# Finer split and re-timing of the Strassen operand sums, the last pair's chain timing, and the first units of the second pass

A Trainium2 kernel in Tile, reviewed for correctness before it was run.

## The reference

~~~python
import numpy as np
import jax
import jax.numpy as jnp
def _softmax(x, axis=-1):
    return jax.nn.softmax(x, axis=axis)
def _gelu(x):
    return jax.nn.gelu(x, approximate=True)
def _silu(x):
    return jax.nn.silu(x)
def _sigmoid(x):
    return jax.nn.sigmoid(x)
def _layernorm(x, axis=-1, eps=1e-05):
    m = jnp.mean(x, axis=axis, keepdims=True)
    v = jnp.var(x, axis=axis, keepdims=True)
    return (x - m) / jnp.sqrt(v + eps)
def _scatter_add(tgt, idx, src, axis=0):
    return tgt.at[idx].add(src)
def _segment_sum(src, seg, n):
    return jax.ops.segment_sum(src, seg, n)
kernel_name = 'mk_recurrent_d1_jaxref_r8_9c4b99'
def setup_inputs(seed: int=0):
    np.random.seed(seed)
    _w = jnp.asarray
    def _L0_attn_setup():
        import jax, jax.numpy as jnp
        import numpy as np
        N_STATE = 64
        SEQ_L = 512
        BATCH, HCH = (16, 64)
        DT_MIN, DT_MAX = (0.001, 0.1)
        def _make_DPLR_HiPPO(N):
            P = np.sqrt(1 + 2 * np.arange(N))
            A = P[:, None] * P[None, :]
            A = np.tril(A) - np.diag(np.arange(N))
            nhippo = -A
            p = 0.5 * np.sqrt(2 * np.arange(1, N + 1) + 1.0)
            q = 2 * p
            S = nhippo + p[:, None] * q[None, :]
            Lambda, V = np.linalg.eig(S)
            Vc = V.conj().T
            p_t = Vc @ p
            q_t = Vc @ q.conj()
            return (Lambda, p_t, q_t, Vc)
        def _ri(z):
            return np.stack([z.real, z.imag], axis=-1).astype(np.float32)
        def _cplx(x_ri):
            return x_ri[..., 0] + 1j * x_ri[..., 1]
        def _s4_kernel(Lambda, p, q, B, Ct, step, L):
            Omega = jnp.exp(-2j * jnp.pi * (jnp.arange(L) / L))
            g = 2.0 / step * ((1.0 - Omega) / (1.0 + Omega))
            c = 2.0 / (1.0 + Omega)
            denom = g[:, None] - Lambda[None, :]
            cauchy = lambda v: (v[None, :] / denom).sum(-1)
            k00 = cauchy(Ct.conj() * B)
            k01 = cauchy(Ct.conj() * p)
            k10 = cauchy(q.conj() * B)
            k11 = cauchy(q.conj() * p)
            at_roots = c * (k00 - k01 * (1.0 / (1.0 + k11)) * k10)
            return jnp.fft.ifft(at_roots, L).real
        key = jax.random.key(seed)
        k_u, k_ct, k_b, k_d, k_ls = jax.random.split(key, 5)
        Lambda, p, q, Vc = _make_DPLR_HiPPO(N_STATE)
        u = jax.random.normal(k_u, (BATCH, HCH, SEQ_L), dtype=jnp.float32)
        Ct_ri = jax.random.normal(k_ct, (1, N_STATE, 2), dtype=jnp.float32) / np.sqrt(N_STATE)
        Bp = jax.random.normal(k_b, (N_STATE, 1), dtype=jnp.float32) / np.sqrt(N_STATE)
        D = jax.random.uniform(k_d, (1,), dtype=jnp.float32)
        log_step = jax.random.uniform(k_ls, (1,), dtype=jnp.float32, minval=np.log(DT_MIN), maxval=np.log(DT_MAX))
        return {'u': u, 'Lambda_ri': jnp.asarray(_ri(Lambda)), 'p_ri': jnp.asarray(_ri(p)), 'q_ri': jnp.asarray(_ri(q)), 'Vc_ri': jnp.asarray(_ri(Vc)), 'Ct_ri': Ct_ri, 'Bp': Bp, 'D': D, 'log_step': log_step}
    _L0_attn_in = _L0_attn_setup()
    def _L0_ffn_setup():
        import jax, jax.numpy as jnp
        import numpy as np
        DIM = 512
        HID = 1376
        R = 16
        SCALING = 32.0 / 16.0
        def _lora_linear(x, w, a, b):
            base = jnp.einsum('bsd,od->bso', x, w)
            low = jnp.einsum('bsr,or->bso', jnp.einsum('bsd,rd->bsr', x, a), b)
            return base + low * SCALING
        key = jax.random.key(seed)
        ks = jax.random.split(key, 10)
        s_in = 1.0 / np.sqrt(DIM)
        s_hid = 1.0 / np.sqrt(HID)
        return {'x': jax.random.normal(ks[0], (4, 256, DIM), jnp.float32), 'w1': jax.random.normal(ks[1], (HID, DIM), jnp.float32) * s_in, 'w3': jax.random.normal(ks[2], (HID, DIM), jnp.float32) * s_in, 'w2': jax.random.normal(ks[3], (DIM, HID), jnp.float32) * s_hid, 'lora_A1': jax.random.normal(ks[4], (R, DIM), jnp.float32) * s_in, 'lora_B1': jax.random.normal(ks[5], (HID, R), jnp.float32) * 0.02, 'lora_A3': jax.random.normal(ks[6], (R, DIM), jnp.float32) * s_in, 'lora_B3': jax.random.normal(ks[7], (HID, R), jnp.float32) * 0.02, 'lora_A2': jax.random.normal(ks[8], (R, HID), jnp.float32) * s_hid, 'lora_B2': jax.random.normal(ks[9], (DIM, R), jnp.float32) * 0.02}
    _L0_ffn_in = _L0_ffn_setup()
    _d = {'L0_attn_u': _L0_attn_in['u'], 'L0_attn_Lambda_ri': _L0_attn_in['Lambda_ri'], 'L0_attn_p_ri': _L0_attn_in['p_ri'], 'L0_attn_q_ri': _L0_attn_in['q_ri'], 'L0_attn_Vc_ri': _L0_attn_in['Vc_ri'], 'L0_attn_Ct_ri': _L0_attn_in['Ct_ri'], 'L0_attn_Bp': _L0_attn_in['Bp'], 'L0_attn_D': _L0_attn_in['D'], 'L0_attn_log_step': _L0_attn_in['log_step'], 'L0_ffn_w1': _L0_ffn_in['w1'], 'L0_ffn_w3': _L0_ffn_in['w3'], 'L0_ffn_w2': _L0_ffn_in['w2'], 'L0_ffn_lora_A1': _L0_ffn_in['lora_A1'], 'L0_ffn_lora_B1': _L0_ffn_in['lora_B1'], 'L0_ffn_lora_A3': _L0_ffn_in['lora_A3'], 'L0_ffn_lora_B3': _L0_ffn_in['lora_B3'], 'L0_ffn_lora_A2': _L0_ffn_in['lora_A2'], 'L0_ffn_lora_B2': _L0_ffn_in['lora_B2']}
    _x0 = _d['L0_attn_u']
    _d['L0_attn_u'] = jax.random.normal(jax.random.fold_in(jax.random.key(seed), 1), (2, 1024, 512), dtype=_x0.dtype)
    del _x0
    return _d
def reference(L0_attn_u, L0_attn_Lambda_ri, L0_attn_p_ri, L0_attn_q_ri, L0_attn_Vc_ri, L0_attn_Ct_ri, L0_attn_Bp, L0_attn_D, L0_attn_log_step, L0_ffn_w1, L0_ffn_w3, L0_ffn_w2, L0_ffn_lora_A1, L0_ffn_lora_B1, L0_ffn_lora_A3, L0_ffn_lora_B3, L0_ffn_lora_A2, L0_ffn_lora_B2):
    def _L0_attn_ref(u, Lambda_ri, p_ri, q_ri, Vc_ri, Ct_ri, Bp, D, log_step):
        import jax, jax.numpy as jnp
        import numpy as np
        N_STATE = 64
        SEQ_L = 512
        BATCH, HCH = (16, 64)
        DT_MIN, DT_MAX = (0.001, 0.1)
        def _make_DPLR_HiPPO(N):
            P = np.sqrt(1 + 2 * np.arange(N))
            A = P[:, None] * P[None, :]
            A = np.tril(A) - np.diag(np.arange(N))
            nhippo = -A
            p = 0.5 * np.sqrt(2 * np.arange(1, N + 1) + 1.0)
            q = 2 * p
            S = nhippo + p[:, None] * q[None, :]
            Lambda, V = np.linalg.eig(S)
            Vc = V.conj().T
            p_t = Vc @ p
            q_t = Vc @ q.conj()
            return (Lambda, p_t, q_t, Vc)
        def _ri(z):
            return np.stack([z.real, z.imag], axis=-1).astype(np.float32)
        def _cplx(x_ri):
            return x_ri[..., 0] + 1j * x_ri[..., 1]
        def _s4_kernel(Lambda, p, q, B, Ct, step, L):
            Omega = jnp.exp(-2j * jnp.pi * (jnp.arange(L) / L))
            g = 2.0 / step * ((1.0 - Omega) / (1.0 + Omega))
            c = 2.0 / (1.0 + Omega)
            denom = g[:, None] - Lambda[None, :]
            cauchy = lambda v: (v[None, :] / denom).sum(-1)
            k00 = cauchy(Ct.conj() * B)
            k01 = cauchy(Ct.conj() * p)
            k10 = cauchy(q.conj() * B)
            k11 = cauchy(q.conj() * p)
            at_roots = c * (k00 - k01 * (1.0 / (1.0 + k11)) * k10)
            return jnp.fft.ifft(at_roots, L).real
        L = u.shape[-1]
        Lambda = _cplx(Lambda_ri)
        p = _cplx(p_ri)
        q = _cplx(q_ri)
        Vc = _cplx(Vc_ri)
        Ct = _cplx(Ct_ri).reshape(-1)
        B = (Vc @ Bp.astype(Vc.dtype)).reshape(-1)
        step = jnp.exp(log_step)[0]
        K = _s4_kernel(Lambda, p, q, B, Ct, step, L).astype(u.dtype)
        n = 2 * L
        y = jnp.fft.irfft(jnp.fft.rfft(u, n=n) * jnp.fft.rfft(K, n=n), n=n)[..., :L]
        return y + D[0] * u
    def _L0_ffn_ref(x, w1, w3, w2, lora_A1, lora_B1, lora_A3, lora_B3, lora_A2, lora_B2):
        import jax, jax.numpy as jnp
        import numpy as np
        DIM = 512
        HID = 1376
        R = 16
        SCALING = 32.0 / 16.0
        def _lora_linear(x, w, a, b):
            base = jnp.einsum('bsd,od->bso', x, w)
            low = jnp.einsum('bsr,or->bso', jnp.einsum('bsd,rd->bsr', x, a), b)
            return base + low * SCALING
        h1 = _lora_linear(x, w1, lora_A1, lora_B1)
        h3 = _lora_linear(x, w3, lora_A3, lora_B3)
        g = jax.nn.silu(h1) * h3
        return _lora_linear(g, w2, lora_A2, lora_B2)
    x = L0_attn_u
    xn = _layernorm(x, axis=-1)
    s = _L0_attn_ref(xn, L0_attn_Lambda_ri, L0_attn_p_ri, L0_attn_q_ri, L0_attn_Vc_ri, L0_attn_Ct_ri, L0_attn_Bp, L0_attn_D, L0_attn_log_step)
    g = _silu(_L0_ffn_ref(xn, L0_ffn_w1, L0_ffn_w3, L0_ffn_w2, L0_ffn_lora_A1, L0_ffn_lora_B1, L0_ffn_lora_A3, L0_ffn_lora_B3, L0_ffn_lora_A2, L0_ffn_lora_B2))
    x = x + s * g
    return x
_drawn_inputs = setup_inputs
def setup_inputs(seed=0):
    import zlib
    import numpy as np
    out = dict(_drawn_inputs(seed))
    spreads = {}
    factors = {'L0_attn_Lambda_ri': 8.0,
     'L0_attn_p_ri': 8.0,
     'L0_attn_q_ri': 8.0,
     'L0_attn_Vc_ri': 8.0,
     'L0_attn_Ct_ri': 8.0,
     'L0_attn_Bp': 8.0,
     'L0_ffn_lora_A1': 3.743,
     'L0_ffn_lora_B1': 3.766,
     'L0_ffn_lora_A3': 2.892,
     'L0_ffn_lora_B3': 2.887,
     'L0_ffn_lora_A2': 2.92,
     'L0_ffn_lora_B2': 2.964}
    for name, (base, spread) in spreads.items():
        noise = np.random.default_rng([zlib.crc32(name.encode()), seed]).standard_normal(out[name].shape)
        drawn = base * np.exp(spread * noise) if base else spread * noise
        out[name] = jnp.asarray(drawn.astype(out[name].dtype))
    for name, factor in factors.items():
        out[name] = (out[name] * factor).astype(out[name].dtype)
    return out
~~~

## The kernel before

This version passed the check below.

Parts that the change does not touch are left out, as marked.

~~~python
import heapq
import itertools
import math
from collections import deque
from contextlib import ExitStack
import concourse.bass as bass
import concourse.tile as tile
from concourse import mybir
from concourse.masks import make_identity, make_upper_triangular
from concourse._compat import with_exitstack
F32 = mybir.dt.float32
I32 = mybir.dt.int32
AF = mybir.ActivationFunctionType
ALU = mybir.AluOpType
P = 128
DIM = 512
NDC = DIM // P
NST = 64
HID = 1376
NHC = (HID + P - 1) // P
R = 16
LORA_SCALE = 32.0 / 16.0
EPS = 1e-5
TB = 512
NTT = TB // P
NPAIR = NHC // 2
LAST = 2 * NPAIR
LASTR = HID - LAST * P
HALF = DIM // 2
JW = 2 * P
LSPLIT = 6 * P
A_AT = {1: 0, 2: 1, 3: 6, 4: 2, 5: 3, 6: 4, 7: 5}
B_AT = {1: 0, 2: 1, 3: 2, 4: 6, 5: 3, 6: 4, 7: 5}
PLACES = ((1, 0), (6, 3), (2, 4), (7, 5), (5, 6), (3, 9), (4, 13))
SOON = ((1, 0), (6, 3), (2, 4), (7, 5), (5, 6), (3, 9), (4, 11))
def newton_rsqrt(nc, pool, v, shape):
    y = pool.tile(shape, F32, tag="rs_y", name="rs_y")
    t = pool.tile(shape, F32, tag="rs_t", name="rs_t")
# ... lines 39 to 46 left out
def exp_neg(nc, pool, x, times):
    magic = 1.5 * 2.0**23
    n = pool.tile([P, 1], F32, tag="ex_n", name="ex_n")
    nx = pool.tile([P, 1], F32, tag="ex_x", name="ex_x")
    r = pool.tile([P, 1], F32, tag="ex_r", name="ex_r")
    p = pool.tile([P, 1], F32, tag="ex_p", name="ex_p")
    two_n = pool.tile([P, 1], I32, tag="ex_2n", name="ex_2n")
# ... lines 54 to 74 left out
    out = pool.tile([P, 1], F32, tag="ex_out", name="ex_out")
# ... lines 76 to 101 left out
):
    nc = tc.nc
    NB = x.shape[0] // TB
    NSB = NB // 2
    NJ = TB // JW
# ... lines 107 to 111 left out
    const = ctx.enter_context(tc.tile_pool(name="const", bufs=1))
    dram = ctx.enter_context(
        tc.tile_pool(name="dram", bufs=1, space=bass.MemoryType.DRAM)
    )
    small = ctx.enter_context(tc.tile_pool(name="small", bufs=2))
    psum = ctx.enter_context(
        tc.tile_pool(name="psum", bufs=1, space=bass.MemoryType.PSUM)
    )
    banks = {"x": 2, "y": 2, "w": 2, "aux": 2}
    def bank(tag):
        return psum.tile([P, 512], F32, tag=tag, name=tag, bufs=banks[tag])
    def aux():
        return bank("aux")
    g_dram = dram.tile([NSB * NJ, P, NHC, 2, JW], F32, name="g_dram")
    b12_dram = dram.tile([P, NSB, 2, TB], F32, name="b12_dram")
    i12_dram = dram.tile([P, 3, TB], F32, name="i12_dram")
    UNITS, HOLD = 2 * NSB * NJ, NSB * NJ
    o_dram = dram.tile([HOLD, 2, P, DIM], F32, name="o_dram")
    ident = const.tile([P, P], F32, name="ident")
    tri = const.tile([P, P], F32, name="tri")
    conv = const.tile([P, DIM + P], F32, name="conv")
    xpool = ctx.enter_context(tc.tile_pool(name="xpool", bufs=1))
    wpool = ctx.enter_context(tc.tile_pool(name="wpool", bufs=2))
    xr = xpool.tile([P, 3, NSB, 2, TB], F32, name="xr")
    tin = ctx.enter_context(ExitStack())
    tinpool = tin.enter_context(tc.tile_pool(name="tinpool", bufs=1, side="right"))
    up = ctx.enter_context(ExitStack())
    upool = up.enter_context(tc.tile_pool(name="upool", bufs=1))
    xt = upool.tile([P, 4, NSB, 2, TB], F32, name="xt")
    t_in = {
        i: tinpool.tile([P, 7, TB], F32, name=f"t_in{i}") for i in (6, 7, 4)
    }
    b12 = [
        upool.tile([P, 2, TB], F32, tag=tag, name=f"b12_{sb}")
        for sb, tag in enumerate(("u3_one", "u3_three"))
    ]
    def value(tag="s"):
        return upool.tile([P, TB], F32, tag=tag, name=tag, bufs={"s": 10, "c": 4}[tag])
    events, now = [], [0.0]
    def at(place, what):
        heapq.heappush(events, (place, next(count), what))
    def after(delay, what):
        at(now[0] + delay, what)
    count = itertools.count()
# ... lines 156 to 164 left out
    def norm_tile(*blocks):
        mv = small.tile([P, len(blocks) * NTT, 2], F32, tag="mv", name="mv")
# ... lines 167 to 169 left out
    def norm_stats(b, tiles):
        for tt in tiles:
            stats = small.tile([P, 6], F32, tag="stats", name="stats")
            nc.vector.bn_stats(stats, x_in[b][tt])
            nc.vector.bn_aggr(norms[b][:, tt, :], stats)
    def act_sums(b, tt):
        if tt == 0:
            sums_of_x[b] = small.tile([P, 3, NTT], F32, tag="act_sums", name="act_sums")
# ... lines 178 to 180 left out
    def act_means(b):
        sums = sums_of_x[b]
        nc.gpsimd.tensor_scalar(sums[:, 1, :], sums[:, 0, :], -1.0 / DIM, None, mult)
        nc.gpsimd.tensor_scalar(norms[b][:, :, 0], sums[:, 0, :], 1.0 / DIM, None, mult)
    def act_squares(b, tt):
        one = slice(tt, tt + 1)
        nc.scalar.activation(
            value("c"),
            x_in[b][tt],
            AF.Square,
            bias=sums_of_x[b][:, 1, one],
            accum_out=sums_of_x[b][:, 2, one],
        )
    def act_variances(b):
        nc.gpsimd.tensor_scalar(
            norms[b][:, :, 1], sums_of_x[b][:, 2, :], 1.0 / DIM, None, mult
        )
    def norm_root(mv, *blocks):
        n = len(blocks) * NTT
        veps = small.tile([P, n], F32, tag="veps", name="veps")
        nc.vector.tensor_scalar(veps, mv[:, :, 1], EPS, None, add)
        rstd = newton_rsqrt(nc, small, veps, [P, n])
        shift = small.tile([P, n], F32, tag="shift", name="shift")
# ... lines 204 to 206 left out
    def normalize(b, on_act=(0, 2)):
        rstd, shift = norms[b]
        for tt, t in enumerate(x_in[b]):
            one = slice(tt, tt + 1)
            if tt in on_act:
                nc.scalar.activation(
                    t, t, AF.Identity, bias=shift[:, one], scale=rstd[:, one]
# ... lines 214 to 216 left out
    def transpose(b, tiles, tag="aux"):
        sb, low = divmod(b, 2)
        for tt in tiles:
            ps = bank(tag)
            for dc in range(NDC):
                nc.tensor.transpose(
                    ps[:, dc * P : (dc + 1) * P],
                    x_in[b][tt][:, dc * P : (dc + 1) * P],
                    ident,
                )
            at_ = slice(tt * P, (tt + 1) * P)
            halves = ps.rearrange("p (c k t) -> p c k t", c=2, k=2)
            if low == 0:
                nc.scalar.copy(xr[:, 0:2, sb, :, at_], halves)
            else:
                nc.scalar.copy(b12[sb][:, :, at_], halves[:, 0])
                nc.scalar.copy(xr[:, 2, sb, :, at_], halves[:, 1])
    def outer_token_sum(sb, name):
        b11, b21, b22 = (xr[:, i, sb] for i in range(3))
        t = [xt[:, i, sb] for i in range(4)]
        one, other = {
            1: (b12[sb], b11),
            2: (t[2], b11),
            3: (b22, b12[sb]),
            4: (b21, t[1]),
        }[name]
        nc.vector.tensor_tensor(t[name - 1], one, other, add if name == 2 else sub)
    def spill():
        for sb in range(NSB):
            nc.sync.dma_start(out=b12_dram[:, sb], in_=b12[sb])
        nc.sync.dma_start(out=i12_dram, in_=xr[:, :, 1, 0, :])
    def inner_token_sum(name, raw):
        src, lo, n = (xr, 0, 3) if raw else (xt, 3, 4)
        to = {i: t[:, lo : lo + n, :] for i, t in t_in.items()}
        b11, b21, b12_, b22 = (src[:, :, s, k, :] for s in range(2) for k in range(2))
        if name == 3:
            nc.vector.tensor_tensor(to[7], b22, b12_, sub)
        elif name == 2:
            nc.vector.tensor_tensor(to[6], to[7], b11, add)
        elif name == 4:
            nc.vector.tensor_tensor(to[4], b21, to[6], sub)
        else:
            nc.vector.tensor_tensor(b12_, b12_, b11, sub)
    def token_operand(i, j):
        n = B_AT[i]
        if j in t_in:
            return t_in[j][:, n, :]
        s, k = {1: (0, 0), 2: (0, 1), 5: (1, 0), 3: (1, 1)}[j]
        return (xr[:, n] if n < 3 else xt[:, n - 3])[:, s, k, :]
    lora = {}
    def lora_tiles():
        lora["d"] = const.tile([P, DIM], F32, tag="lo_d", name="lo_d")
        lora["h"] = const.tile([P, LSPLIT], F32, tag="lo_h", name="lo_h")
    def load_lora(srcs, queue, halves):
        for half in halves:
            lo, hi = ((0, LSPLIT), (LSPLIT, HID))[half]
            for i, (d, h) in enumerate(srcs):
                rows = slice(32 * (len(srcs) * half + i), 32 * (len(srcs) * half + i) + R)
                queue.dma_start(out=lora["d"][rows, :], in_=d)
                queue.dma_start(out=lora["h"][rows, : hi - lo], in_=h[:, lo:hi])
    def lora_factors(group, n, lo, width):
        half = int(lo >= LSPLIT)
        rows = slice(32 * (n * half + group), 32 * (n * half + group) + R)
        lo -= half * LSPLIT
        return lora["d"][rows, :], lora["h"][rows, lo : lo + width]
    def lora_product(ps, v, dc, lo, n, start=True):
        d, h = lora_factors(v, 2, lo, n)
        nc.tensor.matmul(
            ps,
            lhsT=d[:, dc * P : (dc + 1) * P],
            rhs=h,
            start=start,
            stop=True,
            skip_group_check=True,
        )
    def merge(to, ps):
        nc.vector.scalar_tensor_tensor(to, ps, LORA_SCALE, to, mult, add)
    def load_pair(c):
        w = wpool.tile([P, 8, 2, 2, P], F32, tag="w", name="w")
        for v, src in enumerate((w1T, w3T)):
            for half in range(2):
                slot = (1, 2, 0, 3)[2 * v + half]
                rows = src[half * HALF : (half + 1) * HALF, 2 * c * P : 2 * (c + 1) * P]
                nc.sync.dma_start(
                    out=w[:, slot].rearrange("p k m h -> p k (m h)"),
# ... lines 302 to 304 left out
    def merge_pair(c, w, half, tag="aux"):
        ps = [bank(tag), bank(tag)]
        for k in range(2):
            for v in range(2):
                n = slice(k * 2 * P, (k + 1) * 2 * P)
                lora_product(ps[v][:, n], v, 2 * half + k, 2 * c * P, 2 * P, k == 0)
        for v in range(2):
            to = w[:, (1, 2, 0, 3)[2 * v + half]].rearrange("p k m h -> p (k m h)")
            after(1.6 + v, lambda to=to, v=v: merge(to, ps[v]))
    def outer_weight_sums(w, names):
        a21, a11, a12, a22, s1, s2, s3, s4_ = (
            w[:, i].rearrange("p k m h -> p (k m h)") for i in range(8)
        )
        sums = {1: (s1, a21, a22, add), 2: (s2, a22, s3, sub), 3: (s3, a11, a21, sub)}
        sums[4] = (s4_, a12, s2, sub)
        for name in names:
            nc.vector.tensor_tensor(*sums[name])
    def inner_weight_sum(w, s, name):
        a11, a12, a21, a22 = (w[:, 1:, k, m, :] for m in range(2) for k in range(2))
        j = {1: 5, 2: 6, 3: 7, 4: 3}[name]
        s[j] = upool.tile([P, 7, P], F32, tag=f"s{j}", name=f"s{j}")
        first, second, op = {
            1: (a21, a22, add),
            2: (s.get(5), a11, sub),
            3: (a11, a21, sub),
            4: (a12, s.get(6), sub),
        }[name]
        nc.vector.tensor_tensor(s[j], first, second, op)
    def weight_operand(w, s, i, j):
        n = A_AT[i]
        if j in (1, 2, 4):
            k, m = {1: (0, 0), 2: (1, 0), 4: (1, 1)}[j]
            return w[:, 1 + n, k, m, :]
        return s[j][:, n, :]
    def load_last():
        both = const.tile([P, 2, 2 * NDC * LASTR], F32, tag="w2b", name="last")
        w, s = (
            both[:, i].rearrange("p (a b h) -> p a b h", a=n, h=LASTR)
            for i, n in enumerate((2, 4))
        )
        for v, src in enumerate((w1T, w3T)):
            nc.sync.dma_start(
                out=w[:, v], in_=src[:, LAST * P :].rearrange("(dc p) h -> p dc h", p=P)
            )
        return w, s
# ... lines 350 to 361 left out
    def last_sums(w, s):
        a11, a12, a21, a22 = (w[:, v, 2 * k : 2 * k + 2] for v in range(2) for k in range(2))
        nc.gpsimd.tensor_tensor(s[:, 2], a11, a21, sub)
        nc.gpsimd.tensor_tensor(s[:, 1], a22, s[:, 2], sub)
        nc.gpsimd.tensor_tensor(s[:, 0], a21, a22, add)
        nc.gpsimd.tensor_tensor(s[:, 3], a12, s[:, 1], sub)
    w2 = {}
    def load_w2():
        lora_tiles()
        load_lora(((b2T, a2),), nc.sync, (0, 1))
        w2["a"] = wpool.tile([P, 8, DIM], F32, tag="w", name="w2_a")
        w2["b"] = const.tile([P, 3, DIM], F32, tag="w2b", name="w2_b")
# ... lines 374 to 382 left out
    def merge_down(*chunks):
        made = []
        for fc in chunks:
            rows = P if fc < LAST else LASTR
            ps = aux()[:rows, :]
            d, h = lora_factors(0, 1, fc * P, rows)
            nc.tensor.matmul(ps, lhsT=h, rhs=d, start=True, stop=True)
            made.append((w2_chunk(fc), ps))
        for n, m in enumerate(made):
            after(1.6 + n, lambda m=m: merge(*m))
    s4 = {}
    def s4_tile(shape, name):
        return work.tile(shape, F32, name=name, bufs=1)
# ... lines 396 to 415 left out
    def s4_resolvent():
# ... lines 417 to 420 left out
        den = const.tile([P, DIM], F32, tag="lo_d", name="den")
# ... lines 422 to 537 left out
    def s4_matrix():
# ... lines 539 to 580 left out
        yield
    def product(ps, pairs, first):
        for i, (lhsT, rhs) in enumerate(pairs):
            nc.tensor.matmul(
# ... lines 585 to 591 left out
    class Chain:
        def __init__(self, pairs, rows, keep, got, late=0):
            self.pairs, self.rows, self.keep, self.got = pairs, rows, keep, got
            self.late = late
# ... lines 596 to 631 left out
    class Gate:
        def __init__(self, rows, chunk, sb):
            self.rows, self.chunk, self.sb, self.c = rows, chunk, sb, {}
        def put(self, o, c, src=None):
            if o < 20:
                after(1.4, lambda: self.silu(o, c, src))
            else:
                self.c[o] = c
                self.pair_up()
        def silu(self, o, c, src):
            nc.scalar.activation(c, c if src is None else src, AF.Silu)
            self.c[o] = c
# ... lines 644 to 650 left out
    def last_chain(ab, sb):
        a, gate = ab, Gate(LASTR, LAST, sb)
        def pairs(i):
            n = B_AT[i]
            b = xr[:, n, sb] if n < 3 else xt[:, n - 3, sb]
            return [(a[A_AT[i]][:, k, :], b[:, k, :]) for k in range(2)]
        def got(o, c):
            if o < 20:
                gate.put(o, value("c")[:LASTR, :], c)
            else:
                gate.put(o, c)
        return Chain(pairs, LASTR, lambda o: value(), got, 1)
    def pair_chains(c, w, s, order):
        st = {}
        def at(name, o):
            key, n = (name + "_one", o - 11) if o < 20 else (name + "_three", o - 21)
            if key not in st:
                st[key] = upool.tile(
                    [P, 2, TB], F32, tag=key, name=key, bufs=2 if key == "ua_three" else 1
                )
            return st[key][:, n, :]
        def plus(o, to, a, b):
            (nc.vector if o < 20 else nc.gpsimd).tensor_tensor(to, a, b, add)
        def chain(j):
            gate = (
                Gate(P, 2 * c + (j in (5, 4)), int(j in (5, 3))) if j in (2, 5, 3, 4) else None
            )
            early3 = j == 3 and order.index(3) < order.index(5)
            if early3:
                st["early3"] = (gate, {})
            def pairs(i):
                return [(weight_operand(w, s, i, j), token_operand(i, j))]
            def keep(o):
                if j == 1 or j == 7 and o > 20:
                    return at("ua" if j == 1 else "u3", o)
                return value()
            def got(o, m):
                ua = at("ua", o)
                if j == 1:
# ... lines 690 to 695 left out
                elif early3:
                    held = st["early3"][1]
                    held[o] = m
                    if o < 20:
                        held[o] = value("c")
                        nc.scalar.copy(held[o], m)
                else:
                    if j == 5:
                        plus(o, ua, ua, m)
                    t = value("c") if o < 20 else m
                    plus(o, t, ua if j in (2, 3) else at("u3", o), m)
                    gate.put(o, t)
                    if j == 5 and "early3" in st:
                        g3, held = st["early3"]
                        plus(o, held[o], held[o], ua)
                        g3.put(o, held[o])
            return Chain(pairs, P, keep, got)
        return [chain(j) for j in order]
    def conv_product(lhs, x01, sb, tok, tag):
        y, m_ps = bank(tag), bank("w")[:, :P]
        x0, x1, x2, x3 = (lhs[i][:, sb, k, tok] for i in range(2) for k in range(2))
        k = [conv[:, n * P : (n + 1) * P] for n in range(5)]
        def mul(to, x_, by, start=False):
            nc.tensor.matmul(
                to, lhsT=x_, rhs=by, start=start, stop=True, skip_group_check=True
            )
        mul(m_ps, x01[:, sb, tok], k[2], True)
        m = work.tile([P, P], F32, tag="m", name="m", bufs=3)
        nc.scalar.copy(m, m_ps)
        mul(y[:, : 2 * P], x0, conv[:, : 2 * P], True)
        mul(y[:, 2 * P :], x2, conv[:, : 2 * P])
        mul(y[:, 3 * P :], x0, k[3])
# ... lines 728 to 730 left out
        return y, m
    def add_chain(n, ch, places=PLACES):
        made = []
        def step(i):
            if not made:
                made.append(ch())
            made[0].step(i)
        for i, p in places:
            at(7 * n + p, lambda i=i: step(i))
    x_in = {0: load_x(0)}
    warm = const.tile([P, 1], F32, name="warm")
# ... lines 742 to 748 left out
    x_in[1] = load_x(1)
    make_upper_triangular(nc, tri, 1.0, diag=True)
    w_last, s_last = load_last()
    w_pair, s_pair = {0: load_pair(0)}, {c: {} for c in range(NPAIR)}
    x_in[2], x_in[3] = load_x(2), load_x(3)
    w_pair[1] = load_pair(1)
    def keep_warm(ps, n, first=False):
        for i in range(n):
            nc.tensor.matmul(
                ps[:, i % 4 * P : (i % 4 + 1) * P],
                lhsT=ident,
                rhs=ident,
                start=first and i == 0,
                stop=True,
                skip_group_check=True,
            )
    primed = bank("w"), bank("w")
    for ps in primed:
        keep_warm(ps, 12, True)
    ps_last = lora_last()
    mv = norm_tile(0)
# ... lines 770 to 783 left out
    ab_last = last_operands(w_last, s_last)
    def pair_chain(c, n):
        def make():
            if c not in pairs_made:
# ... lines 788 to 790 left out
    pairs_made, orders = {}, {}
    for c in range(NPAIR):
        orders[c] = (1, 2, 6, 7, 5, 3, 4)
    orders[0] = (1, 2, 3, 6, 7, 5, 4)
    orders[NPAIR - 1] = (1, 2, 6, 7, 4, 5, 3)
    soon = dict(SOON)
    add_chain(
        0,
        lambda: last_chain(ab_last, 0),
        ((1, -11), (2, -8), (7, -2), (6, 1.6), (5, 5.6), (3, 8.6), (4, 11.6)),
    )
    add_chain(
        0,
        pair_chain(0, 0),
        ((1, -4), (2, -1.8), (7, 3.6), (6, 4.6), (5, 7.6), (3, 10.6), (4, 13.6)),
    )
    add_chain(0, pair_chain(0, 1), ((1, 12.5), (2, 14.1), (6, 15), (7, 16), (5, 19), (3, 22.5), (4, 24.5)))
    add_chain(3, lambda: last_chain(ab_last, 1), SOON)
    for n in range(2, 7):
        add_chain(n + 2, pair_chain(0, n), SOON if n < 6 else PLACES)
    for c in range(1, NPAIR):
        for n in range(7):
            hurry = (c, n) in ((NPAIR - 2, 6), (NPAIR - 1, 4))
            add_chain(2 + 7 * c + n, pair_chain(c, n), SOON if hurry else PLACES)
    at(-10, lambda: normalize(1))
    at(-9.9, lambda: last_sums(w_last, s_last))
    at(-9, lambda: merge_pair(0, w_pair[0], 0))
    at(-3.8, lambda: merge_pair(0, w_pair[0], 1))
    for i in range(2):
        at(-6 + i, lambda i=i: transpose(1, range(2 * i, 2 * i + 2), "y"))
    for n, name in enumerate((3, 2, 1)):
        at((-2.3, -1.5, -1)[n], lambda name=name: outer_token_sum(0, name))
        at(-0.6 + 0.3 * n, lambda name=name: outer_weight_sums(w_pair[0], (name,)))
    at(0.4, lambda: outer_token_sum(0, 4))
    at(0.8, lambda: outer_weight_sums(w_pair[0], (4,)))
    for tt in range(NTT):
        at(-6 + 0.8 * tt, lambda tt=tt: norm_stats(2, (tt,)))
        at(-1.4 + 0.1 * tt, lambda tt=tt: act_sums(3, tt))
        at(-0.3 + 0.1 * tt, lambda tt=tt: act_squares(3, tt))
    at(-0.9, lambda: act_means(3))
    at(0.2, lambda: act_variances(3))
    at(6.9, lambda: norm_root(mv_late, 2, 3))
    at(7.3, lambda: normalize(2))
    at(7.4, lambda: normalize(3, (0,)))
    for n, place in enumerate((12.1, 12.8, 13.7, 14.4)):
        b, i = divmod(n, 2)
        at(place, lambda b=b, i=i: transpose(2 + b, range(2 * i, 2 * i + 2)))
    for name, when in ((3, 15.7), (2, 15.9), (1, 17.3), (4, 18.4)):
        at(when, lambda name=name: outer_token_sum(1, name))
    at(19.4, spill)
    for name, when in ((1, 12.7), (2, 13.4), (4, 14), (3, 33.3)):
        at(when, lambda name=name: inner_weight_sum(w_pair[0], s_pair[0], name))
    for name, raw, when in (
        (3, True, 20.3),
        (3, False, 21.5),
        (2, True, 23.4),
        (2, False, 25.4),
        (1, True, 35.6),
        (1, False, 38.2),
        (4, True, 40.6),
        (4, False, 43),
    ):
        at(when, lambda name=name, raw=raw: inner_token_sum(name, raw))
    for c in range(NPAIR):
        t0 = 14 + 49 * c
        def ready(j):
            n = orders[c].index(j)
            return 7 * (n + (2 if c == 0 and n > 1 else 0)) + (0 if c == 0 else t0) + 13.3
        if c + 1 < NPAIR:
            nx = c + 1
            def step(what, *args, nx=nx):
                return lambda: what(nx, w_pair[nx], *args)
            if c > 0:
                at(t0 + 7.5, lambda nx=nx: w_pair.update({nx: load_pair(nx)}))
            t1 = t0 + (24 if c == 0 else 16)
            for half in range(2):
                at(5.7 + 3.2 * half if c == 0 else t1 + 5 * half, step(merge_pair, half))
            for n, name in enumerate((3, 2, 1, 4)):
                at(
                    14.5 + 0.2 * n if c == 0 else t1 + 8.5 + 1.5 * n,
                    lambda nx=nx, name=name: outer_weight_sums(w_pair[nx], (name,)),
                )
            for name, when in (
                (3, ready(7)),
                (1, ready(5)),
                (2, ready(5) + 1),
                (4, max(ready(3), ready(5) + 2)),
            ):
                at(
                    when,
                    lambda nx=nx, name=name: inner_weight_sum(w_pair[nx], s_pair[nx], name),
                )
        else:
            at(t0 + 5, load_w2)
            for n in range(6):
                two = (n, n + 6)[: 2 if n < 5 else 1]
                at(t0 + 16.5 + 2 * n, lambda two=two: merge_down(*two))
    g_in, room = {}, {}
    def flat(t):
        return t.rearrange("p a t -> p (a t)")
    def load_g(grp, chunks):
        if grp % 2 == 0:
            g_in[grp] = [
                t[:, : n * DIM].rearrange("p (c m t) -> p c m t", c=n, m=2)
                for t, n in ((flat(t_in[7]), 6), (room.get("w"), NHC - 6))
                if t is not None
            ]
        elif grp not in g_in:
            g = work.tile([P, NHC, 2, JW], F32, tag="g2", name="g2", bufs=1)
            g_in[grp] = [g[:, :6], g[:, 6:]]
        for lo in chunks:
            rows, hi = (P, lo + 2) if lo < LAST else (LASTR, NHC)
            piece = g_in[grp][lo // 6]
            lo_, hi_ = lo % 6, lo % 6 + hi - lo
            nc.sync.dma_start(out=piece[:rows, lo_:hi_], in_=g_dram[grp, :rows, lo:hi])
    def group_piece(grp, i, sums):
        p, n = g_in[grp][i], (3, 2)[i]
        a11, a12, a21, a22 = (
            p[:, k : k + 2 * n - 1 : 2, m] for m in range(2) for k in range(2)
        )
        s2, s3, s4_ = (sums[:, j] for j in range(3))
        parts = [
            lambda t=t, op=op: nc.vector.tensor_tensor(*t, op)
            for t, op in (
                ((s3, a11, a21), sub),
                ((s2, a22, s3), sub),
                ((a21, a21, a22), add),
                ((s4_, a12, s2), sub),
            )
        ]
        return (a11, a12, a22, a21, s2, s3, s4_), parts
    def operands(grp, pieces):
        return [*zip(*pieces), g_in[grp][1][:LASTR, LAST - 6]]
    def second_tokens():
        b12 = flat(t_in[4])[:, 3 * DIM - HALF : 7 * DIM - HALF].rearrange(
            "p (s k t) -> p s k t", s=NSB, k=2
        )
        nc.sync.dma_start(out=b12, in_=b12_dram)
        room["b12"] = b12
    def second_weights():
        pieces = ((w2["a"], 0, 4), (w2["b"], 4, 1))
        b11, b21, b12, b22 = (
            [
                t[:, k : k + 2 * m - 1 : 2, n * HALF : (n + 1) * HALF]
# ... lines 935 to 963 left out
        room["b"] = [
            [w2_chunk(k + 2 * c)[:, n * HALF : (n + 1) * HALF] for c in range(NPAIR)]
            for n in range(2)
            for k in range(2)
        ]
        room["t"] = [room["b"][2], *([t[:, c] for c in range(NPAIR)] for t in (t2, t3, t4))]
        room["wl"] = [*wl, wld]
    def second_g():
        room["w"] = wpool.tile([P, 8 * DIM], F32, tag="w", name="room")
        room["zi"] = flat(t_in[7])[:, 6 * DIM :]
        load_g(0, [LAST, 6])
    second = {}
    t0 = 14 + 49 * (NPAIR - 1)
    at(t0 + 29.5, second_weights)
    at(t0 + 34.5, lambda: load_g(0, [0, 2, 4]))
    at(t0 + 39.5, second_g)
    at(t0 + 42.5, lambda: load_g(0, [8]))
    while events:
        now[0], _, what = heapq.heappop(events)
        what()
    nc.sync.dma_start(out=xr[:, :, 1, 0, :], in_=i12_dram)
    up.close()
    work = ctx.enter_context(tc.tile_pool(name="work2", bufs=2, reuse_waits="tile"))
    b11, b21, _, b22 = room["b"]
    tw, (wl0, wl1, wld) = room["t"], room["wl"]
    s4_work = itertools.chain.from_iterable(
        f() for f in (s4_resolvent, s4_roots, s4_matrix)
    )
    def silu(to, src):
        nc.scalar.activation(to, src, AF.Silu)
    class Place:
        def __init__(self, u):
            self.u, (grp, j) = u, divmod(u, 2)
            self.sb, jj = divmod(grp, NJ)
            tt = jj * (JW // P) + j
            self.tok, self.cut = slice(tt * P, (tt + 1) * P), slice(j * P, (j + 1) * P)
            self.rows = [bass.ds((2 * self.sb + h) * TB + tt * P, P) for h in range(2)]
        def load_in(self):
            self.xin = [
                work.tile([P, DIM], F32, tag="xin", name="xin", bufs=4) for _ in range(2)
# ... lines 1004 to 1006 left out
        def gates(self):
            self.o = [
                work.tile([P, DIM], F32, tag="o", name="o", bufs=8) for _ in range(2)
            ]
        def conv(self, h, tag):
            return conv_product(lhs[h], x01[h], self.sb, self.tok, tag)
        def set_aside(self, h):
            nc.sync.dma_start(out=o_dram[self.u, h], in_=self.o[h])
        def take_back(self):
            self.gates()
            for h in range(2):
                nc.sync.dma_start(out=self.o[h], in_=o_dram[self.u, h])
        def result(self, h, y, cols=slice(0, DIM), last=False):
            o, (y, m) = self.o[h][:, cols], y
            if cols.stop == DIM:
                late = y[:, HALF:].rearrange("p (n t) -> p n t", n=2)
                nc.vector.tensor_tensor(late, late, m.unsqueeze(1).broadcast_to([P, 2, P]), add)
            nc.vector.tensor_tensor(o, o, y[:, cols], mult)
            (nc.vector if last else nc.gpsimd).tensor_tensor(o, o, self.xin[h][:, cols], add)
            nc.sync.dma_start(out=out[self.rows[h], cols], in_=o)
    def unit(u, read, held=None):
        a11, a12, a22, s1, s2, s3, s4_, gl = read
        pl = Place(u)
        cut, last = pl.cut, u == UNITS - 1
        xb, wb, yb = (bank(tag)[:, :HALF] for tag in ("x", "w", "y"))
        pl.gates()
        o0, o1 = pl.o
        if u >= HOLD:
            pl.load_in()
        lo, hi = slice(0, HALF), slice(HALF, DIM)
        def mul(ps, a, b, start=False, more=()):
            chunks = [t[:, c, cut] for t in a for c in range(t.shape[1])]
            product(ps, list(zip(chunks, b)) + list(more), start)
        def snapshot(name):
            t = work.tile([P, HALF], F32, tag=name, name=name, bufs=2)
            nc.scalar.copy(t, xb)
            return t
        mul(xb, a11, b11, True)
        z1 = snapshot("z1")
        yield
        mul(wb, a12, b21, True, [(gl[:, 0, cut], wl0)])
        nc.vector.tensor_tensor(o0[:, lo], z1, wb, add)
        if held:
            held.result(0, held.conv(0, "aux"))
        yield
        mul(xb, s2, tw[1])
        z2 = snapshot("z2")
        silu(o0[:, lo], o0[:, lo])
        if held:
            held.result(1, held.conv(1, "aux"))
        yield
        mul(yb, s3, tw[2], True, [(gl[:, 1, cut], wl1)])
        yield
        mul(xb, s1, tw[0])
        z4 = snapshot("z4")
        nc.vector.tensor_tensor(o1[:, hi], z4, yb, add)
        p3 = xb, s4_, b22, False, [(gl[:, 0, cut], wl1)]
        p4 = yb, a22, tw[3], False, [(gl[:, 1, cut], wld)]
        if last:
            silu(o1[:, hi], o1[:, hi])
            y = [pl.conv(0, "aux"), pl.conv(1, "aux")]
            pl.result(1, y[1], hi)
            pl.result(0, y[0], lo)
            yield
            mul(*p4)
            nc.vector.tensor_tensor(o1[:, lo], z2, yb, add)
            silu(o1[:, lo], o1[:, lo])
            yield
            mul(*p3)
            pl.result(1, y[1], lo)
            silu(o0[:, hi], xb)
            pl.result(0, y[0], hi, True)
            return
        y0 = pl.conv(0, "aux") if u >= HOLD else None
        yield
        mul(*p3)
        silu(o0[:, hi], xb)
        if u >= HOLD:
            y1 = pl.conv(1, "aux")
# ... lines 1086 to 1089 left out
        mul(*p4)
        nc.vector.tensor_tensor(o1[:, lo], z2, yb, add)
        silu(o1, o1)
        if u >= HOLD:
# ... lines 1094 to 1096 left out
    def sums_room():
        return work.tile([P, 3, NPAIR, JW], F32, tag="s2", name="s2", bufs=2)
    def following(grp):
        sums = sums_room()
        two = [
            group_piece(grp, i, sums[:, :, c]) for i, c in enumerate((slice(3), slice(3, NPAIR)))
        ]
        return operands(grp, [t[0] for t in two]), two[0][1] + two[1][1]
    def run(units, parts=(), s4_steps=0, s4_from=0):
        units, parts = deque(units), deque(parts)
        for n in itertools.count():
# ... lines 1108 to 1112 left out
            if parts:
                parts.popleft()()
            for _ in range(s4_steps if n >= s4_from else 0):
                next(s4_work, None)
        for part in parts:
            part()
    room_ = flat(t_in[4])[:, 5 * HALF :].rearrange("p (n c t) -> p n c t", n=3, c=3)
    two = [group_piece(0, 0, room_), group_piece(0, 1, sums_room()[:, :, 3:])]
    read = operands(0, [t[0] for t in two])
    (s3, s2, s1, s4_), t = zip(two[0][1], two[1][1]), second["t"]
    for part in (*s3, *s2):
        part()
    s4_loads()
    load_g(1, range(0, NHC, 2))
    after_, more = following(1)
    run([unit(0, read), unit(1, read)], [*t[:2], *s1, *s4_, *t[2:], *more], 4, 4)
    second_tokens()
    lhs = [[xr[:, 0], xr[:, 1]], [room["b12"], xr[:, 2]]]
    x01 = [work.tile([P, NSB, TB], F32, name=f"x01_{h}", bufs=1) for h in range(2)]
    token_sums = [
        lambda h=h: nc.vector.tensor_tensor(
            x01[h], lhs[h][0][:, :, 0, :], lhs[h][0][:, :, 1, :], add
        )
        for h in range(2)
    ]
    held = {}
    def hold(u):
        held[u] = Place(u - HOLD)
        held[u].take_back()
    read = after_
    load_g(2, range(0, NHC, 2))
    after_, more = following(2)
    hold(HOLD)
    nothing = [lambda: None]
    run(
        [unit(2, read), unit(3, read)],
        [*nothing * 2, *token_sums, *more],
        8,
    )
    for _ in s4_work:
        pass
    for u in range(HOLD, UNITS):
        grp, j = divmod(u, 2)
        ahead = grp + 1 < UNITS // 2
        if u + 1 < UNITS:
            hold(u + 1)
        held[u].load_in()
        if j == 0:
            read = after_
            if ahead:
                load_g(grp + 1, range(0, NHC, 2))
        more = ()
        if ahead and j == 1:
            after_, more = following(grp + 1)
        run([unit(u, read, held[u])], more)
_OUT = ((2, 1024, 512), "float32")
def _tables():
    import numpy as np
    lp, lc, j = np.arange(P)[:, None], np.arange(NDC)[None, :], np.arange(P)
    l = 4 * lp + lc
    cos, sin = np.cos(np.pi * l / DIM), np.sin(np.pi * l / DIM)
    turn = 2.0 * np.pi * (l[:, :, None] * j % DIM) / DIM
    return {
        "half_row": np.concatenate([cos.T.ravel(), sin.T.ravel()])[None, :].astype(np.float32),
        "half_col": np.stack([cos, sin, cos / DIM, sin / DIM], axis=1).astype(np.float32),
        "dft": np.stack([np.cos(turn), np.sin(turn)], axis=1).astype(np.float32),
    }
def kernel(**inputs):
# ... lines 1181 to 1216 left out
    for name, a in given.items():
        a = np.ascontiguousarray(a)
        arrays[f"in_{name}_dram"] = a
        args.append(
            nc.dram_tensor(
# ... lines 1222 to 1225 left out
    res = nc.dram_tensor(
# ... lines 1227 to 1233 left out
~~~

## The change

The change spreads VectorE work so that TensorE waits less for operands. Inner token sums are issued one operand at a time instead of three or four, inner weight sums go out in two pieces, and several outer sums, the spill and two ScalarE square passes move to quieter places in the event order. Near the end, one chain of the last pair is drained a little later. The first two units of the second pass split their first accumulation, so that the last chunk's matmul is issued one step after the others.

~~~diff
--- before.py
+++ after.py
@@ -244,12 +244,12 @@
     def spill():
         for sb in range(NSB):
             nc.sync.dma_start(out=b12_dram[:, sb], in_=b12[sb])
         nc.sync.dma_start(out=i12_dram, in_=xr[:, :, 1, 0, :])
-    def inner_token_sum(name, raw):
-        src, lo, n = (xr, 0, 3) if raw else (xt, 3, 4)
-        to = {i: t[:, lo : lo + n, :] for i, t in t_in.items()}
-        b11, b21, b12_, b22 = (src[:, :, s, k, :] for s in range(2) for k in range(2))
+    def inner_token_sum(name, n):
+        to = {i: t[:, n, :] for i, t in t_in.items()}
+        src = xr[:, n] if n < 3 else xt[:, n - 3]
+        b11, b21, b12_, b22 = (src[:, s, k, :] for s in range(2) for k in range(2))
         if name == 3:
             nc.vector.tensor_tensor(to[7], b22, b12_, sub)
         elif name == 2:
             nc.vector.tensor_tensor(to[6], to[7], b11, add)
@@ -328,9 +328,12 @@
             2: (s.get(5), a11, sub),
             3: (a11, a21, sub),
             4: (a12, s.get(6), sub),
         }[name]
-        nc.vector.tensor_tensor(s[j], first, second, op)
+        def piece(n):
+            nc.vector.tensor_tensor(s[j][:, n], first[:, n], second[:, n], op)
+        piece(slice(0, 4))
+        after(0.9, lambda: piece(slice(4, 7)))
     def weight_operand(w, s, i, j):
         n = A_AT[i]
         if j in (1, 2, 4):
             k, m = {1: (0, 0), 2: (1, 0), 4: (1, 1)}[j]
@@ -708,9 +711,9 @@
                     if j == 5 and "early3" in st:
                         g3, held = st["early3"]
                         plus(o, held[o], held[o], ua)
                         g3.put(o, held[o])
-            return Chain(pairs, P, keep, got)
+            return Chain(pairs, P, keep, got, 0.7 if (c, j) == (NPAIR - 1, order[5]) else 0)
         return [chain(j) for j in order]
     def conv_product(lhs, x01, sb, tok, tag):
         y, m_ps = bank(tag), bank("w")[:, :P]
         x0, x1, x2, x3 = (lhs[i][:, sb, k, tok] for i in range(2) for k in range(2))
@@ -810,9 +813,12 @@
         add_chain(n + 2, pair_chain(0, n), SOON if n < 6 else PLACES)
     for c in range(1, NPAIR):
         for n in range(7):
             hurry = (c, n) in ((NPAIR - 2, 6), (NPAIR - 1, 4))
-            add_chain(2 + 7 * c + n, pair_chain(c, n), SOON if hurry else PLACES)
+            places = SOON if hurry else PLACES
+            if (c, n) == (NPAIR - 1, 5):
+                places = (*PLACES[:-1], (4, 13.5))
+            add_chain(2 + 7 * c + n, pair_chain(c, n), places)
     at(-10, lambda: normalize(1))
     at(-9.9, lambda: last_sums(w_last, s_last))
     at(-9, lambda: merge_pair(0, w_pair[0], 0))
     at(-3.8, lambda: merge_pair(0, w_pair[0], 1))
@@ -825,33 +831,25 @@
     at(0.8, lambda: outer_weight_sums(w_pair[0], (4,)))
     for tt in range(NTT):
         at(-6 + 0.8 * tt, lambda tt=tt: norm_stats(2, (tt,)))
         at(-1.4 + 0.1 * tt, lambda tt=tt: act_sums(3, tt))
-        at(-0.3 + 0.1 * tt, lambda tt=tt: act_squares(3, tt))
+        at((-0.3, -0.2, 1.7, 1.8)[tt], lambda tt=tt: act_squares(3, tt))
     at(-0.9, lambda: act_means(3))
-    at(0.2, lambda: act_variances(3))
+    at(1.9, lambda: act_variances(3))
     at(6.9, lambda: norm_root(mv_late, 2, 3))
     at(7.3, lambda: normalize(2))
     at(7.4, lambda: normalize(3, (0,)))
     for n, place in enumerate((12.1, 12.8, 13.7, 14.4)):
         b, i = divmod(n, 2)
         at(place, lambda b=b, i=i: transpose(2 + b, range(2 * i, 2 * i + 2)))
-    for name, when in ((3, 15.7), (2, 15.9), (1, 17.3), (4, 18.4)):
+    for name, when in ((3, 15.7), (2, 15.9), (1, 21.2), (4, 21.4)):
         at(when, lambda name=name: outer_token_sum(1, name))
-    at(19.4, spill)
+    at(22.5, spill)
     for name, when in ((1, 12.7), (2, 13.4), (4, 14), (3, 33.3)):
         at(when, lambda name=name: inner_weight_sum(w_pair[0], s_pair[0], name))
-    for name, raw, when in (
-        (3, True, 20.3),
-        (3, False, 21.5),
-        (2, True, 23.4),
-        (2, False, 25.4),
-        (1, True, 35.6),
-        (1, False, 38.2),
-        (4, True, 40.6),
-        (4, False, 43),
-    ):
-        at(when, lambda name=name, raw=raw: inner_token_sum(name, raw))
+    for name, when, apart in ((3, 21.6, 0.9), (2, 26, 0.9), (1, 36, 1.1), (4, 43.5, 1.3)):
+        for n in range(7):
+            at(when + apart * n, lambda name=name, n=n: inner_token_sum(name, n))
     for c in range(NPAIR):
         t0 = 14 + 49 * c
         def ready(j):
             n = orders[c].index(j)
@@ -866,16 +864,16 @@
             for half in range(2):
                 at(5.7 + 3.2 * half if c == 0 else t1 + 5 * half, step(merge_pair, half))
             for n, name in enumerate((3, 2, 1, 4)):
                 at(
-                    14.5 + 0.2 * n if c == 0 else t1 + 8.5 + 1.5 * n,
+                    47.5 + 1.8 * n if c == 0 else t1 + 8.5 + 1.5 * n,
                     lambda nx=nx, name=name: outer_weight_sums(w_pair[nx], (name,)),
                 )
             for name, when in (
                 (3, ready(7)),
                 (1, ready(5)),
-                (2, ready(5) + 1),
-                (4, max(ready(3), ready(5) + 2)),
+                (2, ready(5) + 4),
+                (4, max(ready(3), ready(5) + 8)),
             ):
                 at(
                     when,
                     lambda nx=nx, name=name: inner_weight_sum(w_pair[nx], s_pair[nx], name),
@@ -1023,9 +1021,9 @@
                 nc.vector.tensor_tensor(late, late, m.unsqueeze(1).broadcast_to([P, 2, P]), add)
             nc.vector.tensor_tensor(o, o, y[:, cols], mult)
             (nc.vector if last else nc.gpsimd).tensor_tensor(o, o, self.xin[h][:, cols], add)
             nc.sync.dma_start(out=out[self.rows[h], cols], in_=o)
-    def unit(u, read, held=None):
+    def unit(u, read, held=None, wait=False):
         a11, a12, a22, s1, s2, s3, s4_, gl = read
         pl = Place(u)
         cut, last = pl.cut, u == UNITS - 1
         xb, wb, yb = (bank(tag)[:, :HALF] for tag in ("x", "w", "y"))
@@ -1040,9 +1038,16 @@
         def snapshot(name):
             t = work.tile([P, HALF], F32, tag=name, name=name, bufs=2)
             nc.scalar.copy(t, xb)
             return t
-        mul(xb, a11, b11, True)
+        if wait:
+            pairs = [t[:, c, cut] for t in a11 for c in range(t.shape[1])]
+            pairs = list(zip(pairs, b11))
+            product(xb, pairs[:-1], True)
+            yield
+            product(xb, pairs[-1:], False)
+        else:
+            mul(xb, a11, b11, True)
         z1 = snapshot("z1")
         yield
         mul(wb, a12, b21, True, [(gl[:, 0, cut], wl0)])
         nc.vector.tensor_tensor(o0[:, lo], z1, wb, add)
@@ -1124,9 +1129,9 @@
         part()
     s4_loads()
     load_g(1, range(0, NHC, 2))
     after_, more = following(1)
-    run([unit(0, read), unit(1, read)], [*t[:2], *s1, *s4_, *t[2:], *more], 4, 4)
+    run([unit(u, read, wait=True) for u in range(2)], [*t[:2], *s1, *s4_, *t[2:], *more], 4, 5)
     second_tokens()
     lhs = [[xr[:, 0], xr[:, 1]], [room["b12"], xr[:, 2]]]
     x01 = [work.tile([P, NSB, TB], F32, name=f"x01_{h}", bufs=1) for h in range(2)]
     token_sums = [
~~~

## The check

The check is the build for the chip, then a run in the instruction-level simulator with its race detector on. The run must end, and the outputs must be finite and agree with the reference within bounds. The ways it can end:

A. it passes
B. a data race: two accesses to the same memory (SBUF, PSUM or DRAM) that nothing orders, a PSUM bank conflict among them
C. a semaphore race: a wait that different increments can meet, or an increment or clear that is not ordered with a wait and can change what the wait sees
D. deadlock or hang: instructions wait on each other for ever, whether the build finds the cycle, the simulator stops, or the run times out
E. NaN or inf turns up in an output or on the way
F. wrong values: finite, but they differ from the reference by more than the check allows
G. a read of memory that was never written or still holds another tile's data, or an access out of bounds
H. the build refuses the kernel: no space, an operand or instruction that the hardware rules do not allow, or a check of the builder such as low-precision accumulation
I. the chip stops the program with an error

## The review, before the run

Emission order follows the `events` heap, and Tile derives dependencies from that order. The main risk is therefore a sum emitted after its reader, or an in-place update emitted before a raw reader.

**Token sums, sub-block 1.** `outer_token_sum(1, ·)` now runs at 15.7, 15.9, 21.2 and 21.4.
- `last_chain(ab_last, 1)` starts at 21 with SOON. It needs t2 at 24, t3 at 26, t1 at 27 and t4 at 32, and all are written by 21.4.
- `inner_token_sum(3, n)` runs at 21.6 + 0.9n. Its first use of t1 is n=3 at 24.3, and of t4 is n=6 at 27.0.
- Name 2 runs at 26 + 0.9n, always 4.4 after name 3 for the same n. It ends at 31.4, and chain j=6 starts at 35.
- Name 4 ends at 51.3, and chain j=4 starts at 56. `t_in[7]` is complete at 27, and chain j=7 starts at 42.

**In-place update.** `nc.vector.tensor_tensor(b12_, b12_, b11, sub)` now runs from 36 to 42.6.
- Raw readers all come earlier: `outer_token_sum(1, ·)` (to 21.4), name 3 (to 27), `last_chain` (to 32) and `spill` (22.5).
- The reader of the changed data, chain j=5, starts at 49.
- The first write is later than the old 35.6, and the raw readers, some of them moved later too, still all end by 32, so no raw reader is newly exposed. All seven n are written, so nothing is read unwritten.

**`b12` slots.** They share the `u3_one` and `u3_three` tags. `u3` belongs to chain j=7, which for pair 0 starts at 42. The spill at 22.5 is still well ahead.

**Weight sums in two pieces.** Piece `slice(0, 4)` covers i=1,2,4,5, and `slice(4, 7)` covers i=6,7,3.
- Pair 0: s5 at 12.7/13.6, s6 at 13.4/14.3, s3 at 14/14.9. Each half is written before the matching half reads it.
- Pair 1: outer sums run from 47.5 to 52.9. Inner name 3 is at 55.3, name 1 at 62.3/63.2, name 2 at 66.3/67.2 and name 4 at 70.3/71.2.
- Pair 1's chains start at 63 (j=1), 77 (j=6), 84 (j=7), 91 (j=5) and 98 (j=3). Every operand is ready.
- Later pairs leave wider margins before their chains. For c=1, name 4 ends at 113.2 and pair 2's j=3 starts at 147.
- Each single-slot `s{j}` is rewritten no earlier than `ready(j)`, 0.3 after the old chain's last possible step.

**Squares.** `act_squares(3, ·)` ends at 1.8, `act_variances` is at 1.9 and `norm_root` at 6.9. The scratch `value("c")` has no reader. At 1.7 only about one or two of the four slots should be held by the last chunk's gate.

**Last pair, chain 5.** `late` 0.7 is below the 1 already used by the second `last_chain` with step gaps no wider than these, so the delayed reads still precede the next accumulation. Step 4 moves from 258 to 258.5. Chain j=3 uses `ua` about seven places behind, so the order holds. This chain reads `s5`, not `w`, so `second_g` taking the `w` slot at 249.5 is unaffected. `load_g(0, [8])` at 252.5 depends on chain j=4, which is unchanged.

**`wait` in `unit`.** `product(xb, pairs[:-1], True)` followed by `product(xb, pairs[-1:], False)` gives 4 + 1 matmuls with one start. The PSUM page of the Trainium skill says a matmul without the first flag adds where the bit is set. `mul(xb, s2, tw[1])` already relies on that. `z1` is taken after the fifth matmul, and each unit has its own `x` bank.

**Parts and S4 steps.** The extra yield moves unit steps later relative to `parts`, which only helps operands that parts produce. The in-place `a21` add destroys nothing a product reads raw. S4 work shifts by about one iteration against the units.

**Least trusted place.** This is the interleaving in `run` with `s4_from` 5, because its body and the S4 bank use are not shown. S4 output (`conv`) is consumed only for `u >= HOLD`, after the drain loop.

No new tiles, shapes or dtypes appear, and the arithmetic is the same.

A 89%, B 1%, C 1%, D 3%, E 1%, F 2%, G 2%, H 1%, I 0%

Forecast: A.

## The result

The version passed the check. It also gave the right result on a Trainium2 chip.

## An earlier try

An earlier version of this change gave wrong values:

~~~text
output 0 (2, 1024, 512): relative error 1.224e-01 (under 2e-2 is asked for); farthest at (0, 244, 213): -13.176390647888184 for -27.50168228149414
~~~

From that version to this one:

~~~diff
--- before.py
+++ after.py
@@ -799,19 +799,19 @@
     soon = dict(SOON)
     add_chain(
         0,
         lambda: last_chain(ab_last, 0),
         ((1, -11), (2, -8), (7, -2), (6, 1.6), (5, 5.6), (3, 8.6), (4, 11.6)),
     )
     add_chain(
         0,
         pair_chain(0, 0),
-        ((1, -4.5), (2, -2.5), (7, 3.6), (6, 4.6), (5, 7.6), (3, 10.6), (4, 13.6)),
+        ((1, -4), (2, -1.8), (7, 3.6), (6, 4.6), (5, 7.6), (3, 10.6), (4, 13.6)),
     )
     add_chain(0, pair_chain(0, 1), ((1, 12.5), (2, 14.1), (6, 15), (7, 16), (5, 19), (3, 22.5), (4, 24.5)))
     add_chain(3, lambda: last_chain(ab_last, 1), SOON)
     for n in range(2, 7):
         add_chain(n + 2, pair_chain(0, n), SOON if n < 6 else PLACES)
     for c in range(1, NPAIR):
         for n in range(7):
             hurry = (c, n) in ((NPAIR - 2, 6), (NPAIR - 1, 4))
             places = SOON if hurry else PLACES
~~~

## Which parts matter

Each of these was run through the same check:

- the change without its part at lines 248 to 251 (from `def inner_token_sum(name, raw):`) of the kernel before: gave wrong values ("output 0 (2, 1024, 512): relative error 2.797e+01 (under 2e-2 is asked for); farthest at (1, 761, 332): -3015.93701171875 for -43.289798736572266")
- the change without its part at lines 1044 to 1128 (from `mul(xb, a11, b11, True)`) of the kernel before: passed the check

## Why

Emission order comes from the `events` heap, and Tile builds its dependencies from that order. A reader therefore gets the value it wants only if the write that makes that value is popped before it and the next write to the same operand after it. The counts below assume that a chain step emits its matmul at its own place, because the `Chain` body is not printed. The failure of the earlier try agrees with that assumption; the other failing run does not test it.

**Places against the LoRA merge.** `merge_pair(0, w_pair[0], 1)` is popped at -3.8. Its merges follow at `after(1.6 + v, ...)`: slot 2 (a12) at -2.2 and slot 3 at -1.2. Step 2 of pair 0's first chain reads `w[:, 1 + n, k, m, :]` with `A_AT[2]` = 1, which is slot 2.
- The passing version emits it at -1.8, which is 0.4 after the merge.
- The earlier try had `(2, -2.5)`, which is 0.3 before it. The product then used a12 without its low-rank part, and the merge became a later write.
- Nothing raced, because Tile ordered the write after the read. The result was finite and wrong, with relative error 1.224e-01. Restoring `(1, -4), (2, -1.8)` was the only edit.
- Step 1 reads slot 1, merged at -7.4, so that merge came first in both versions. Only the pair of places was run, not each alone.

**Signature and callers of `inner_token_sum`.** The new loop passes `n` from 0 to 6. With the old body kept, `n` lands in `raw`, so n = 0 selects `xt` and n = 1..6 selects `xr`, six times over.
- Names 3, 2 and 4 merely recompute the same values.
- Name 1 is in place: `nc.vector.tensor_tensor(b12_, b12_, b11, sub)`. Six trips leave b12 - 6·b11 in the three `xr` operands. The run without this part gave relative error 2.797e+01.
- In the full change each n touches one operand once, so the subtraction happens once.

**Raw readers before the in-place update.** Name 1 runs from 36 to 42.6. The raw readers end earlier: `outer_token_sum(1, ·)` at 21.4, name 3 at 27, `spill` at 22.5, and the second `last_chain` at 32. Chain j=5 of pair 0, which wants the new value, starts at 49. Starting name 1 at 27, for example, would put its n = 2 write at 29.2, before the second `last_chain` reads that operand at 30, and would damage the last chunk in the same silent way (not run).

**Delayed outer token sums.** t1 is written at 21.2 and t4 at 21.4. The first readers are name 3 at n = 3 (24.3) and n = 6 (27.0). `last_chain` reads them at 27 and 32. Moving t1 past 24.3 would feed name 3 an operand not yet written (not run).

**Two-piece weight sums.** The second piece comes 0.9 after the first. Name 2 reads s5 and name 4 reads s6, each in the same halves and later. For pair 1 the inner sums run from 55.3 to 71.2. The earliest chain that needs one is j=6 at 77.

**The `wait` split.** `product(xb, pairs[:-1], True)` followed by `product(xb, pairs[-1:], False)` is one accumulation with one start, and `z1` is copied after both. The change without this part also passed, so the split is not needed for correctness.

The runs do not isolate the 13.5 place with `late` 0.7, the moved squares or the new delays for names 2 and 4. They passed as part of the whole change. The counts above cover the delays; the places of the other two are counted in the review.

## On a chip

A simulator pass by itself would leave open whether the silicon agrees on the order of PSUM and SBUF accesses; here the version also gave the right result on a Trainium2 chip. That rests on the reported chip result. Nothing shown says how many chip runs were made or how fast they were.

## The review in hindsight

The forecast was right. The deciding step was working out the heap places for each sum and its readers, above all the in-place update: it counted 36 to 42.6 for the write and showed that name 3, `last_chain` and `spill` all read before it.

Two points remain. The review named the interleaving in `run` with `s4_from` 5 as the least trusted place, because its body is not shown. The full change passed with it and the change without that part passed too, so no run shows a fault there. The earlier try failed at a place in the heap.

It also never compared pair 0's first chain with `merge_pair`. The gap there is only 0.4, between the merge at -2.2 and the step at -1.8. Those lines were not in the change, so skipping them did no harm here, but the earlier try failed exactly there. The delay in `after(1.6 + v, ...)` would have shown it.

## What to carry to other kernels

When a kernel orders its work by numeric places, list every writer and reader of each operand with its effective place, adding delays such as `after(1.6 + v, ...)`, and check the sign of each gap. A reader moved ahead of an in-place merge raises no race, because the framework orders the pair as emitted; in the earlier try it was the comparison with the reference that showed it. When one call over many operands becomes one call per operand, confirm that any in-place update touches each operand exactly once.
